# A change to a kernel

A Trainium2 kernel in raw Bass. Each change is traced through the code before it is run; then its result is given, and at the end why.

## The inputs

From the reference program:

~~~python
kernel_name = 'mk_adaln_d1_jaxref_r4_b4c9d0'
~~~

The reference program's inputs, by name, type and shape:

~~~text
L0_attn_x: float32 [1, 4096, 256]
L0_attn_Wq: float32 [256, 256]
L0_attn_bq: float32 [256]
L0_attn_Wk: float32 [256, 256]
L0_attn_bk: float32 [256]
L0_attn_Wv: float32 [256, 256]
L0_attn_bv: float32 [256]
L0_attn_Wo: float32 [256, 256]
L0_attn_bo: float32 [256]
L0_ffn_gate_w: float32 [256, 8]
L0_ffn_gate_b: float32 [8]
L0_ffn_W1: float32 [8, 256, 1024]
L0_ffn_b1: float32 [8, 1024]
L0_ffn_W2: float32 [8, 1024, 256]
L0_ffn_b2: float32 [8, 256]
L0_c: float32 [1, 256]
L0_wmod: float32 [256, 1536]
~~~

## The kernel

This version passes the check below. Parts that the changes do not touch are left out, as marked.

~~~python
from contextlib import ExitStack
import concourse.bass as bass
from concourse import mybir
ALU = mybir.AluOpType
ACT = mybir.ActivationFunctionType
AX = mybir.AxisListType
F32 = mybir.dt.float32
F32R = mybir.dt.float32r
BF16 = mybir.dt.bfloat16
U32 = mybir.dt.uint32
I32 = mybir.dt.int32
P = 128
S = 4096
D = 256
KD = D // P
H = 16
HD = D // H
GH = 4
G = H // GH
NT = S // P
C = 512
NC = S // C
CB = C // P
TERMS = 6
ROWS = TERMS * HD
STACK = ROWS + 3
PARTS = 3 * HD
E = 8
FF = 1024 // P
TILES = (2 * S + E * (P - 1)) // P
# ... lines 31 to 39 left out
LOADS = 4
K_TERM = [0, 0, 0, 1, 1, 2]
Q_TERM = [0, 1, 2, 0, 1, 0]
# ... lines 43 to 51 left out
def load_stack(eng, to, parts, order, heads, tokens, done, rows=STACK):
    for row, of, n in stack_runs(order, rows):
        eng.dma_start(to[row:row + n], parts[of:of + n, heads, tokens]).then_inc(done, 16)
class Tally:
    def __init__(self, sem, base=0):
        self.sem, self.base, self.n = sem, base, 0
# ... lines 58 to 62 left out
def attention_inputs(nc, dram, keep):
    with ExitStack() as ctx:
        def sb(name, shape, dt):
            return ctx.enter_context(nc.sbuf_tensor(name, shape, dt))
        def psum(name, shape, dt):
            return ctx.enter_context(nc.psum_tensor(name, shape, dt))
        def sem(name):
            return ctx.enter_context(nc.semaphore(name))
        ident, gates, v, mod_cols = keep["ident"], keep["gates"], keep["v"], keep["mod_cols"]
# ... lines 72 to 116 left out
        x_in = [sem(f"x_in_{n}") for n in range(LOADS)]
# ... lines 118 to 130 left out
        turned = sem("turned")
# ... lines 132 to 171 left out
        def _(pool):
# ... lines 173 to 194 left out
            for w, high, low in ((wk_turned, wk_high, wk_low), (wq_turned, wq_high, wq_low)):
                nc.gpsimd.tensor_tensor(low[:], w[:], high[:], ALU.subtract).then_inc(pool_step, 1)
            pool.wait_ge(pool_step, 10 + 2 * KD)
        @block.scalar
        def _(act):
# ... lines 200 to 209 left out
            nc.scalar.activation(silu[:, 0, :], ccol[:], ACT.Exp, scale=-1.0).then_inc(c_exp, 1)
# ... lines 211 to 213 left out
            nc.scalar.copy(mod_raw[:], ps_turn[:, 0, 0:8]).then_inc(act_step, 1)
            nc.scalar.copy(gate_raw[:], ps_k[:, 0, :].rearrange("p (a d) -> p a d", a=2)).then_inc(act_step, 1)
            act.wait_ge(var_ready, 1)
            nc.scalar.activation(std[:], var[:], ACT.Sqrt, bias=eps[:, 0:1]).then_inc(std_ready, 1)
# ... lines 218 to 220 left out
            def normalise(c):
                u = c % 2
                if c >= 2:
                    act.wait_ge(turned, c - 1)
                for j in range(CB):
                    t = c * CB + j
                    nc.scalar.activation(xn[:, u, j, :], x[:, t, :], ACT.Identity, scale=rstd[:, t:t + 1],
                                         bias=shift[:, t:t + 1]).then_inc(xn_ready, 1)
            def modulate(c):
                u = c % 2
                if c >= 2:
                    act.wait_ge(v_ready, c - 1)
                act.wait_ge(turned, c + 1)
                for k in range(KD):
                    nc.scalar.activation(hT_high[:, u, k, :], ps_turn[:, k, :], ACT.Identity,
                                         scale=mod_cols[:, 2 + k:3 + k],
                                         bias=mod_cols[:, k:k + 1]).then_inc(high_ready, 1)
                for k in range(KD):
                    nc.scalar.activation(hT[:, u, k, :], ps_turn[:, k, :], ACT.Identity,
                                         scale=mod_cols[:, 2 + k:3 + k],
                                         bias=mod_cols[:, k:k + 1]).then_inc(h_ready, 1)
            def keep_one(c, n, full, ps, scale, bias):
# ... lines 243 to 245 left out
                for m in range(KD):
                    nc.scalar.activation(full[:, m, :], ps[:, m, :], ACT.Identity, scale=scale,
                                         bias=bias[:, m:m + 1]).then_inc(kq_kept, 1)
# ... lines 249 to 259 left out
        def _(pe):
# ... lines 261 to 276 left out
            def turn(c):
# ... lines 278 to 285 left out
                last.then_inc(turned, 1)
            def project(c, n_out, w_high, w_low, ps):
# ... lines 288 to 291 left out
                for m in range(KD):
                    cols = slice(m * P, (m + 1) * P)
# ... lines 294 to 318 left out
        def _(dve):
# ... lines 320 to 326 left out
            nc.vector.tensor_tensor(silu[:, 3, :], silu[:, 2, :], ccol[:], ALU.mult).then_inc(silu_ready, 1)
            dve.wait_ge(silu_ready, 1)
            dve.wait_ge(pool_step, 2)
            for k in range(KD):
                nc.vector.tensor_scalar(silu_rows[:, k, :], ones[:], silu[:, 3, k:k + 1], None,
                                        ALU.mult).then_inc(rows_ready, 1)
            for n in range(LOADS):
                dve.wait_ge(x_in[n], 16)
                with dve.Fori(n * NT // LOADS, (n + 1) * NT // LOADS) as t:
                    nc.vector.bn_stats(stats[:, bass.ds(t, 1), :].rearrange("p a s -> p (a s)"),
                                       x[:, bass.ds(t, 1), :].rearrange("p a d -> p (a d)")).then_inc(stats_ready, 1)
# ... lines 338 to 345 left out
            nc.vector.scalar_tensor_tensor(out=var[:], in0=dev2[:], scalar=0.25, in1=m2d[:], op0=ALU.mult,
                                           op1=ALU.add).then_inc(var_ready, 1)
# ... lines 348 to 350 left out
            nc.vector.scalar_tensor_tensor(out=shift[:], in0=mean2[:], scalar=-0.5, in1=rstd[:], op0=ALU.mult,
                                           op1=ALU.mult).then_inc(norm_ready, 1)
# ... lines 353 to 364 left out
            nc.vector.scalar_tensor_tensor(out=gates[:], in0=gate_sign[:], scalar=-1.0, in1=gate_size[:],
                                           op0=ALU.add, op1=ALU.mult).then_inc(cols_ready, 1)
            dve.wait_ge(w_in, 16 * 6)
            def split(c, n, full, parts, kept):
                u = c % 2
                dve.wait_ge(kq_kept, (2 * c + n + 1) * KD)
                if c >= 2:
                    dve.wait_ge(kept[u], 16 * (c // 2))
# ... lines 373 to 378 left out
                nc.vector.tensor_tensor(parts[:, u, 2], full[:], parts[:, u, 1],
                                        ALU.subtract).then_inc(parts_ready, 1)
            def split_low(c):
# ... lines 382 to 385 left out
                nc.vector.tensor_tensor(hT_low[:, 0], hT[:, u], hT_high[:, u], ALU.subtract).then_inc(low_ready, 1)
            rows = bv_rows[:].rearrange("p (h d) -> p h d", h=H)
            split_low(0)
            for c in range(NC):
# ... lines 390 to 394 left out
                nc.vector.tensor_tensor(v[:, c * CB:(c + 1) * CB, :, 0:HD],
                                        ps_v[:].rearrange("p j (h d) -> p j h d", h=H),
                                        rows.unsqueeze(1).to_broadcast([P, CB, H, HD]),
                                        ALU.add).then_inc(v_kept, 1)
# ... lines 399 to 404 left out
def score_shifts(nc, dram, keep):
    with ExitStack() as ctx:
        def sb(name, shape, dt):
            return ctx.enter_context(nc.sbuf_tensor(name, shape, dt))
        def psum(name, shape, dt):
            return ctx.enter_context(nc.psum_tensor(name, shape, dt))
        def sem(name):
            return ctx.enter_context(nc.semaphore(name))
        ident = keep["ident"]
# ... lines 414 to 418 left out
        SETS = H * NT // P
# ... lines 420 to 435 left out
        rest = sb("sh_rest", [P, SETS, P], F32)
# ... lines 437 to 453 left out
        turned = sem("sh_turned")
# ... lines 455 to 457 left out
        def load(eng, n, name):
            for part in range(TOKEN_PARTS):
                for m in range(KD):
                    of = dram[name][0:HD, m * HH:(m + 1) * HH, part * W:(part + 1) * W]
                    eng.dma_start(high[n][:, m, part * W:(part + 1) * W], of.rearrange("d h s -> h d s")
                                  ).then_inc(high_in[n][part], 16)
# ... lines 464 to 496 left out
        def _(pe):
# ... lines 498 to 518 left out
            nc.tensor.transpose(ps_small[0:H, 0:P], longest[:], ident[:]).then_inc(small_ready, 1)
# ... lines 520 to 526 left out
            ins.then_inc(turned, 1)
            pe.wait_ge(shift_ready, 2)
            nc.tensor.transpose(ps_small[0:1, 2 * P:3 * P], widest[:], ident[:]).then_inc(small_ready, 1)
        @block.vector
        def _(dve):
            dve.wait_ge(high_in[0][0], 16 * KD)
            dve.wait_ge(pool_step, 4)
            for m in range(KD):
                nc.vector.tensor_tensor(first_keys[:, m],
                                        high[0][:, m, 0:FIRST_KEYS].unsqueeze(1).to_broadcast([P, HH, FIRST_KEYS]),
                                        own[:].unsqueeze(2).to_broadcast([P, HH, FIRST_KEYS]),
                                        ALU.mult).then_inc(keys_ready, 1)
# ... lines 539 to 551 left out
            nc.vector.scalar_tensor_tensor(out=bound2[:], in0=ps_norm[1][:], scalar=SLACK * SLACK,
                                           in1=longest[:].unsqueeze(2).to_broadcast([P, H, NT]),
                                           op0=ALU.mult, op1=ALU.mult).then_inc(bound2_ready, 1)
# ... lines 555 to 559 left out
            nc.vector.tensor_scalar(shift[:], width[:], -1.0, None, ALU.mult).then_inc(shift_ready, 1)
# ... lines 561 to 565 left out
            dve.wait_ge(turned, 1)
# ... lines 567 to 570 left out
            nc.vector.tensor_copy(parts[:, 1], rest[:]).then_inc(parts_ready, 1)
            dve.wait_ge(parts_ready, 2)
            nc.vector.tensor_tensor(parts[:, 2], rest[:], parts[:, 1], ALU.subtract).then_inc(parts_ready, 1)
# ... lines 574 to 581 left out
def row_maxima(nc, dram, keep):
    with ExitStack() as ctx:
        def sb(name, shape, dt):
            return ctx.enter_context(nc.sbuf_tensor(name, shape, dt))
        def psum(name, shape, dt):
            return ctx.enter_context(nc.psum_tensor(name, shape, dt))
        def sem(name):
            return ctx.enter_context(nc.semaphore(name))
        ident, ident_bf, mask = keep["ident"], keep["ident_bf"], keep["mask_qk"]
# ... lines 591 to 593 left out
        Q_IN = 16 * len(stack_runs(Q_TERM, ROWS))
        CUT = 5
        k_rows = sb("mx_k_rows", [ROWS, GH, S], BF16)
        q_rows = sb("mx_q_rows", [ROWS, GH, C], BF16)
# ... lines 598 to 605 left out
        q_in = sem("mx_q_in")
        scored = sem("mx_scored")
        reduced = sem("mx_reduced")
        joined = sem("mx_joined")
        turned = sem("mx_turned")
# ... lines 611 to 621 left out
        def _(sp):
            sp.sem_inc(stored, 16)
            needed = sp.value_load(keep["too_wide"][0:1, 0:1], min_val=0, max_val=1)
            with sp.If(needed > 0):
                with sp.Fori(0, G) as g:
                    with sp.Fori(0, NC) as tile:
                        r = g * NC + tile
                        sp.wait_ge(turned, r + 1)
# ... lines 630 to 635 left out
                            to = dram["q_parts"][PARTS + part, bass.ds(g * GH, GH), bass.ds(tile * C, C)]
# ... lines 637 to 640 left out
        def _(pe):
            pe.sem_inc(turned, 1)
            needed = pe.value_load(keep["too_wide"][0:1, 0:1], min_val=0, max_val=1)
            with pe.If(needed > 0):
                with pe.Fori(0, G) as g:
                    def tile_scores(tile, last):
                        base = pe.snap(g * GROUP_UNITS + units_before(tile))
                        r = g * NC + tile
                        pe.wait_ge(q_in, r * Q_IN + Q_IN)
                        pe.wait_ge(k_in, r * K_IN + K_IN)
                        unit = 0
                        for h in range(GH):
                            for j in range(CB):
# ... lines 654 to 663 left out
                                ins.then_inc(scored, 1)
                                unit += 1
                        if not last:
                            for h in range(GH):
# ... lines 668 to 671 left out
                                nc.tensor.matmul(out, ident_bf[:], mask[:], start=False, stop=True).then_inc(scored, 1)
                                unit += 1
                        if not isinstance(tile, int) or tile > 0:
                            with pe.Fori(0, tile) as kc:
                                for u in range(U):
                                    pe.wait_ge(reduced, base + kc * U + (unit + u + 1))
                                    h, j = u // CB, u % CB
                                    nc.tensor.matmul(ps[:, (unit + u) % BANKS, :], q_rows[:, h, j * P:(j + 1) * P],
                                                     k_rows[:, h, bass.ds(kc * C, C)], start=True,
                                                     stop=True).then_inc(scored, 1)
                        pe.wait_ge(joined, g * GROUP_JOINS + joins_before(tile) + tile * 2 + (0 if last else 2))
                        pe.wait_ge(cut, r * CUT + 1)
                        nc.tensor.transpose(ps_turn[:, 0:P], best[:], ident[:]).then_inc(turned, 1)
                    over_tiles(pe, tile_scores)
        @block.vector
        def _(dve):
# ... lines 688 to 690 left out
            with dve.If(needed > 0):
                with dve.Fori(0, G) as g:
                    def tile_maxima(tile, last):
# ... lines 694 to 696 left out
                        dve.wait_ge(turned, r + 1)
                        unit = 0
                        for h in range(GH):
                            for j in range(CB):
                                dve.wait_ge(scored, base + (unit + 1))
# ... lines 702 to 705 left out
                        if not last:
                            for h in range(GH):
                                dve.wait_ge(scored, base + (unit + 1))
# ... lines 709 to 714 left out
                        if not isinstance(tile, int) or tile > 0:
                            with dve.Fori(0, tile) as kc:
                                dve.wait_ge(joined, joins + kc * 2 + (0 if last else 2))
                                for u in range(U):
                                    dve.wait_ge(scored, base + kc * U + (unit + u + 1))
# ... lines 720 to 723 left out
                        dve.wait_ge(turned, r + 2)
# ... lines 725 to 737 left out
def attention(nc, dram, keep):
    with ExitStack() as ctx:
        def sb(name, shape, dt):
            return ctx.enter_context(nc.sbuf_tensor(name, shape, dt))
        def psum(name, shape, dt):
            return ctx.enter_context(nc.psum_tensor(name, shape, dt))
        def sem(name):
            return ctx.enter_context(nc.semaphore(name))
        ident, v, mixed = (keep[n] for n in ("ident", "v", "mixed"))
        CT = 32
        BANKS = 3
        WIDE = BANKS * C
        RING = 6
        LAG = 3
        TILE_COUNT = G * NC
# ... lines 753 to 759 stand in the diff
        warm = sb("at_warm", [P, 1], F32)
        zeros = sb("at_zeros", [P, CT], F32)
        ps_s = psum("at_scores", [P, 2, WIDE], F32)
# ... lines 763 to 769 stand in the diff
        q_there = sem("at_q_there")
        pv_done = sem("at_pv_done")
        masked = sem("at_masked")
        out_read = sem("at_out_read")
        turned = sem("at_turned")
        inverted = sem("at_inverted")
        normed = sem("at_normed")
        def tile_steps(tile):
            steps = []
            edges = [j for j in (2, 4, 3) if tile * CB + j < NT]
            column = 0
            for j in edges:
                width = C - (j - 1) * P
                steps.append([tile * CB + j, C - width, 0 if j == 2 else 1, 0 if j == 2 else column, width])
                column += 0 if j == 2 else GH * width
            for n, kb in enumerate([tile * CB + 1] + [b for b in range(tile * CB + 1)]):
                steps.append([kb, 0, 2, n * GH * C, C])
            return steps
# ... lines 788 to 793 left out
        def chunk_base(g, tile):
            return g * group_chunks + sum(chunks_of[:tile])
# ... lines 796 to 807 left out
        def edge_runs(tile, n):
            runs = []
            for i, step in enumerate(tiles[tile]):
# ... lines 811 to 817 left out
                    + sum(masks_of[tile][:n + 1]))
        block = ctx.enter_context(nc.Block())
        @block.sync
        def _(sp):
            def load_keys(g):
                half = g % 2
                load_stack(sp, k_rows[:, half * GH * S:(half + 1) * GH * S].rearrange("r (h s) -> r h s", h=GH),
# ... lines 825 to 846 stand in the diff
                    while done < width:
                        at = column + done
                        part = min(width - done, C - at % C)
                        q = q_at + h * C + first + done
                        k = k_at + h * S + kb * P
                        for b in range(0, P, CT):
                            ins = nc.tensor.matmul(ps_s[b:b + CT, c % 2, at:at + part], k_rows[:, k + b:k + b + CT],
                                                   q_rows[:, q:q + part], start=True, stop=True)
                        done += part
                ins.then_inc(scored, 1)
            def product(g, tile, i):
# ... lines 858 to 862 left out
                if kb > tile * CB:
                    pe.wait_ge(masked, masks_upto(g, tile, place(step, GH - 1)[0]))
# ... lines 865 to 871 left out
            def transposes(r):
# ... lines 873 to 877 left out
                ins.then_inc(turned, 1)
# ... lines 879 to 883 left out
            def products(upto):
                while pv[0] < G:
                    g, tile, i = pv
                    if chunk_base(g, tile) + place(tiles[tile][i], GH - 1)[0] >= upto:
# ... lines 888 to 890 left out
                    if pv[2] == len(tiles[tile]):
                        pv[1:] = [tile + 1, 0]
                        if tile + 1 == NC:
                            pv[0:2] = [g + 1, 0]
            turn = 0
            for c, (g, tile, n) in enumerate(order):
# ... lines 897 to 903 stand in the diff
                    turn += 1
                products(c - LAG + 1)
            for upto in range(len(order) - LAG + 1, len(order) + 1):
                pe.wait_ge(exped, upto + 1)
                products(upto)
            transposes(turn)
        @block.gpsimd
        def _(pool):
            for c, (g, tile, n) in enumerate(order):
                for k, (column, spacing, count) in enumerate(edge_runs(tile, n)):
# ... lines 914 to 925 left out
        def _(act):
            nc.scalar.activation(warm[:], ident[:, 0:1], ACT.Exp).then_inc(exped, 1)
            for c, (g, tile, n) in enumerate(order):
                act.wait_ge(scored, c + 1)
# ... lines 930 to 937 left out
        def _(dve):
# ... lines 939 to 941 left out
            for r in range(TILE_COUNT):
                g, tile = r // NC, r % NC
                dve.wait_ge(pv_done, step_base(g, tile) + len(tiles[tile]))
                if r > 0:
                    dve.wait_ge(turned, r)
                nc.vector.tensor_copy(out_T[:], ps_o[:]).then_inc(out_read, 1)
                dve.wait_ge(turned, r + 1)
# ... lines 949 to 952 left out
                nc.vector.tensor_tensor(to.rearrange("p j (h d) -> p j h d", h=GH), heads[:, :, :, 0:HD],
                                        inv[:].unsqueeze(3).to_broadcast([P, CB, GH, HD]),
                                        ALU.mult).then_inc(normed, 1)
def route(nc, dram, keep):
    with ExitStack() as ctx:
        def sb(name, shape, dt):
            return ctx.enter_context(nc.sbuf_tensor(name, shape, dt))
        def psum(name, shape, dt):
            return ctx.enter_context(nc.psum_tensor(name, shape, dt))
        def sem(name):
            return ctx.enter_context(nc.semaphore(name))
        ident, gates, mod_cols, mixed = (keep[n] for n in ("ident", "gates", "mod_cols", "mixed"))
# ... lines 965 to 1011 left out
        owner = sb("rt_owner", [P, TILES + 1], F32)
# ... lines 1013 to 1019 left out
        x_in = [sem(f"rt_x_in_{u}") for u in range(2)]
# ... lines 1021 to 1035 left out
        x_turned = sem("rt_x_turned")
        h_kept = sem("rt_h_kept")
        scored = sem("rt_scored")
# ... lines 1039 to 1048 left out
        ends_ready = sem("rt_ends_ready")
        ends_cleared = sem("rt_ends_cleared")
        bias_ready = sem("rt_bias_ready")
        x_v = dram["x"].rearrange("a (t p) d -> p (a t) d", p=P)
        block = ctx.enter_context(nc.Block())
        def pairs(eng, body, begin, end):
            with eng.Fori(begin, end) as it:
# ... lines 1056 to 1062 stand in the diff
        def _(sp):
            def store_sum(c):
                chunk = bass.ds(c * CB, CB)
                sp.dma_start(sum_v[:, chunk, :], mixed[:, chunk, :]).then_inc(x_stored, 16)
            def load(c, u, it):
                chunk = bass.ds(c * CB, CB)
                sp.wait_ge(m_turned, c + 1)
                sp.dma_start(m_now[:, u], mixed[:, chunk, :]).then_inc(m_in[u], 16)
                sp.wait_ge(sum_ready, c + 1)
# ... lines 1072 to 1081 stand in the diff
                             dram["W2"][e].rearrange("e (f p) d -> p (e f) d", p=P)
                             ).then_inc(keep["weights_in"], 16)
            def load_more(c, u, it):
                load(c, u, it)
                load_w2(c)
            for u in range(2):
                load_more(u, u, 0)
            pairs(sp, load_more, 1, PAIRS // 2)
            pairs(sp, load, PAIRS // 2, PAIRS)
            sp.dma_start(keep["b2"][:], dram["b2"].rearrange("(a e) d -> a e d", a=1).partition_broadcast(P)
                         ).then_inc(keep["weights_in"], 16)
# ... lines 1093 to 1095 left out
            sp.dma_start(dram["sums"][S:S + P, :], zeros[:, 0:D]).then_inc(x_stored, 16)
            sp.wait_ge(ends_ready, 1)
            for e in range(E):
                end = sp.value_load(end_int[0:1, e:e + 1], min_val=e * QROWS, max_val=e * QROWS + S)
                sp.dma_start(dram["queue"][bass.ds(end, P), :], zeros[:]).then_inc(ends_cleared, 16)
# ... lines 1101 to 1106 left out
        def _(pool):
# ... lines 1108 to 1127 left out
            nc.gpsimd.tensor_tensor(bo_gated[:], bo_gated[:], gates[:, 0, :], ALU.mult).then_inc(pool_step, 1)
            pool.wait_ge(pool_step, 11)
            def add_bias(c, u, it):
                pool.wait_ge(x_in[u], it * 16 + 16)
                nc.gpsimd.tensor_tensor(x_now[:, u], x_now[:, u],
                                        bo_gated[:].unsqueeze(1).to_broadcast([P, CB, D]),
                                        ALU.add).then_inc(x_biased, 1)
# ... lines 1135 to 1153 left out
        def _(pe):
            pe.wait_ge(w_in, 16 * 5)
            nc.tensor.transpose(ps_t[:, 0, 0:E * FF], b1_rows[:], ident[0:E * FF, 0:E * FF]).then_inc(b1_turned, 1)
# ... lines 1157 to 1159 left out
            pe.sem_inc(scored, 1)
            pe.wait_ge(pool_step, 11)
            def project(c, u, it):
                pe.wait_ge(m_in[u], it * 16 + 16)
# ... lines 1164 to 1176 left out
            def score_chunk(c, u):
# ... lines 1178 to 1183 left out
                ins.then_inc(x_turned, 1)
# ... lines 1185 to 1190 left out
                ins.then_inc(scored, 1)
# ... lines 1192 to 1215 left out
        def _(act):
# ... lines 1217 to 1222 left out
            act.dma_start(b1_rows[:], dram["b1"].rearrange("e (f p) -> (e f) p", p=P)).then_inc(w_in, 16)
            act.wait_ge(b1_turned, 1)
            nc.scalar.copy(keep["b1"][:], ps_t[:, 0, 0:E * FF]).then_inc(bias_ready, 1)
# ... lines 1226 to 1232 left out
            def keep_turned(c):
                act.wait_ge(m_turned, c + 3)
                act.wait_ge(projected, c + 1)
                nc.scalar.copy(aT[:], ps_a[:]).then_inc(a_kept, 1)
            def normalise(c, u, it):
                act.wait_ge(var_ready, c + 1)
                nc.scalar.activation(std[:], mean_var[:, :, 1], ACT.Sqrt, bias=eps[:, 0:1]).then_inc(std_ready, 1)
                act.wait_ge(norm_ready, c + 1)
                if not isinstance(it, int) or it > 0:
                    act.wait_ge(scattered[u], it * SCATTERS)
                for j in range(CB):
                    nc.scalar.activation(xs[:, u, j, 0:D], mixed[:, bass.ds(c * CB + j, 1), :].rearrange("p a d -> p (a d)"),
                                         ACT.Identity, scale=rstd[:, j:j + 1],
                                         bias=shift[:, j:j + 1]).then_inc(xs_ready, 1)
                act.wait_ge(x_turned, c + 1)
                act.wait_ge(scored, c + 1)
                for k in range(KD):
                    ins = nc.scalar.activation(hT[:, k, :], ps_t[:, k, :], ACT.Identity,
                                               scale=mod_cols[:, 6 + k:7 + k], bias=mod_cols[:, 4 + k:5 + k])
# ... lines 1252 to 1263 left out
        def _(dve):
# ... lines 1265 to 1272 left out
            def sum_chunk(c, u):
                step = Tally(dve_step, c * STEPS + first)
                dve.wait_ge(projected, c + 2)
                nc.vector.tensor_tensor(gated[:], ps_o[:], gates[:, 0, :].unsqueeze(1).to_broadcast([P, CB, D]),
                                        ALU.mult).then_inc(o_read, 1)
# ... lines 1278 to 1280 left out
                nc.vector.tensor_tensor(chunk, gated[:], x_now[:, u], ALU.add).then_inc(sum_ready, 1)
# ... lines 1282 to 1296 left out
                nc.vector.scalar_tensor_tensor(out=shift[:], in0=mean_var[:, :, 0], scalar=-1.0, in1=rstd[:],
                                               op0=ALU.mult, op1=ALU.mult).then_inc(norm_ready, 1)
                assert step.n == STEPS
            def route_chunk(c, u):
# ... lines 1301 to 1305 left out
                dve.wait_ge(scored, c + 2)
                nc.vector.tensor_tensor(score[:], ps_g[:, 0:CB * E].rearrange("p (j e) -> p j e", e=E),
                                        gate_b[:].unsqueeze(1).to_broadcast([P, CB, E]),
                                        ALU.add).then_inc(score_kept, 1)
# ... lines 1310 to 1385 left out
            step.inc(nc.vector.tensor_scalar(keep["owner"][:], owner[0:1, :], -1.0, None, ALU.add))
            step.inc(nc.vector.tensor_scalar(keep["owner_of"][:], owner[:], -1.0 - E, None, ALU.add))
            step.inc(nc.vector.tensor_tensor(begun[0:1], begun[0:1],
                                             offset_step[:].unsqueeze(1).to_broadcast([1, TILES + 1, E]), ALU.mult))
            step.wait(dve)
            step.inc(nc.vector.tensor_reduce(row[:], begun[0:1], AX.X, ALU.add))
            step.wait(dve)
            step.inc(nc.vector.scalar_tensor_tensor(out=row[:], in0=tile_no[0:1, :], scalar=float(P), in1=row[:],
                                                    op0=ALU.mult, op1=ALU.subtract))
            step.wait(dve)
            step.inc(nc.vector.tensor_scalar(keep["row_of_tile"][:], row[:], queue_end[0:1, E - 1:E], None, ALU.min))
            step.wait(dve)
def experts(nc, dram, keep):
    with ExitStack() as ctx:
        def sb(name, shape, dt):
            return ctx.enter_context(nc.sbuf_tensor(name, shape, dt))
        def psum(name, shape, dt):
# ... lines 1403 to 1410 stand in the diff
        sign = sb("ex_sign", [P, 1], F32)
        padding = sb("ex_padding", [P, 1], F32)
        lead = sb("ex_lead", [P, TILES], F32)
        grown = sb("ex_grown", [P, TILES], F32)
        den = sb("ex_den", [P, 1], F32)
# ... lines 1416 to 1421 stand in the diff
        ps_x = psum("ex_ps_x", [P, C], F32)
        ps_h = [psum(f"ex_ps_h_{i}", [P, C], F32) for i in range(HALVES)]
        ps_hT = psum("ex_ps_hT", [P, FF, P], F32)
# ... lines 1425 to 1430 stand in the diff
        h_copied = [sem(f"ex_h_copied_{i}") for i in range(HALVES)]
        h_turned = sem("ex_h_turned")
        rectified = sem("ex_rectified")
        out_done = sem("ex_out_done")
        y_ready = sem("ex_y_ready")
        y_added = sem("ex_y_added")
        meta_step = sem("ex_meta_step")
        meta_read = sem("ex_meta_read")
        grown_ready = sem("ex_grown_ready")
# ... lines 1440 to 1473 stand in the diff
                pool.indirect_dma_start(dram["sums"],
                                        bass.IndirectOffsetOnAxis(ap=answer_to[:, tile:tile + 1], axis=0),
                                        y[:, tile % 2, :], None, compute_op=ALU.add).then_inc(y_added, 16)
            pool.wait_ge(y_added, 16 * TILES)
        @block.tensor
        def _(pe):
            def turn_rows(tile, u, loads):
                pe.wait_ge(x_in[u], loads * 16)
                pe.wait_ge(xT_ready, tile + 1)
# ... lines 1483 to 1499 stand in the diff
                pe.wait_ge(rectified, tile * FF + FF)
                for f in range(FF):
                    ins = nc.tensor.transpose(ps_hT[:, f, :], h[:, f * P:(f + 1) * P], ident[:])
                ins.then_inc(h_turned, 1)
            def second_layer(tile, u):
                e = pe.value_load(owner[0:1, bass.ds(tile, 1)], min_val=0, max_val=E - 1)
                pe.wait_ge(rectified, tile * FF + 2 * FF)
                pe.wait_ge(y_ready, tile + 1)
                for f in range(FF):
                    ins = nc.tensor.matmul(ps_y[u][:, 0:D], hT[:, f, :],
# ... lines 1510 to 1532 stand in the diff
                nc.scalar.activation(grown[:, bass.ds(tile, 1)], lead[:, bass.ds(tile, 1)],
# ... lines 1534 to 1556 stand in the diff
                row = x_tile[:, u, :]
                step.inc(nc.vector.tensor_scalar(sign[:], row[:, FIRST:FIRST + 1], owner_of[:, bass.ds(tile, 1)], 2.0,
                                                 ALU.is_equal, ALU.mult))
                step.inc(nc.vector.tensor_scalar(padding[:], row[:, TOKEN:TOKEN + 1], 0.0, spill[:, 0:1],
                                                 ALU.is_equal, ALU.mult))
                step.wait(dve)
                step.inc(nc.vector.scalar_tensor_tensor(out=lead[:, bass.ds(tile, 1)], in0=sign[:], scalar=-1.0,
                                                        in1=row[:, APART:APART + 1], op0=ALU.add, op1=ALU.mult))
                nc.vector.scalar_tensor_tensor(out=answer_to[:, bass.ds(tile, 1)], in0=padding[:], scalar=-1.0,
                                               in1=row[:, TOKEN:TOKEN + 1], op0=ALU.add,
                                               op1=ALU.add).then_inc(meta_read, 1)
                dve.wait_ge(meta_read, tile + 1)
                assert step.n == META
            def copy_hidden(tile):
                dve.wait_ge(hidden[1], tile + 1)
                nc.vector.tensor_copy(h[:, C:2 * C], ps_h[1][:]).then_inc(h_copied[1], 1)
            SHARE = 3
            def answer(tile, u):
                e = dve.value_load(owner[0:1, bass.ds(tile, 1)], min_val=0, max_val=E - 1)
                step = Tally(share_step, tile * SHARE)
                dve.wait_ge(grown_ready, tile + 1)
                step.inc(nc.vector.tensor_scalar_add(den[:], grown[:, bass.ds(tile, 1)], 1.0))
# ... lines 1579 to 1585 stand in the diff
                step.wait(dve)
# ... lines 1587 to 1610 stand in the diff
        dram[name] = nc.dram_tensor(name, (PARTS + STACK - ROWS, H, S), BF16).ap()
    dram["queue"] = nc.dram_tensor("queue", (E * QROWS, WIDTH), F32).ap()
    dram["sums"] = nc.dram_tensor("sums", (S + P, D), F32).ap()
    with ExitStack() as outer:
        def kept(ctx, name, shape, dt):
            keep[name] = ctx.enter_context(nc.sbuf_tensor("kept_" + name, shape, dt))
        keep = {"weights_in": outer.enter_context(nc.semaphore("weights_in"))}
        kept(outer, "ident", [P, P], F32)
        kept(outer, "gates", [P, 2, D], F32)
        kept(outer, "mod_cols", [P, 8], F32)
        kept(outer, "mixed", [P, NT, D], F32)
        with ExitStack() as inner:
            kept(inner, "ident_bf", [P, P], BF16)
            kept(inner, "mask_qk", [P, P], BF16)
            keep["k_in"] = inner.enter_context(nc.semaphore("k_in"))
            kept(inner, "too_wide", [1, 1], I32)
            kept(inner, "v", [P, NT, H, HD + 1], F32)
            attention_inputs(nc, dram, keep)
            kept(inner, "k_rows", [STACK, 2 * GH * S], BF16)
# ... lines 1630 to 1636 stand in the diff
        kept(outer, "owner_of", [P, TILES + 1], F32)
        kept(outer, "spill", [P, 1], F32)
        kept(outer, "owner", [1, TILES + 1], I32)
        kept(outer, "row_of_tile", [1, TILES + 1], I32)
        route(nc, dram, keep)
        experts(nc, dram, keep)
INPUTS = {
    "x": "L0_attn_x", "Wq": "L0_attn_Wq", "bq": "L0_attn_bq", "Wk": "L0_attn_Wk", "bk": "L0_attn_bk",
    "Wv": "L0_attn_Wv", "bv": "L0_attn_bv", "Wo": "L0_attn_Wo", "bo": "L0_attn_bo",
    "gate_w": "L0_ffn_gate_w", "gate_b": "L0_ffn_gate_b", "W1": "L0_ffn_W1", "b1": "L0_ffn_b1",
    "W2": "L0_ffn_W2", "b2": "L0_ffn_b2", "c": "L0_c", "wmod": "L0_wmod",
# ... lines 1648 to 1653 left out
    arrays, dram = {}, {}
# ... lines 1655 to 1657 left out
        dram[name] = nc.dram_tensor(f"in_{name}", a.shape, mybir.dt.from_np(a.dtype), kind="ExternalInput").ap()
# ... lines 1659 to 1661 left out
~~~

## The check

Each version is built for the chip and then run in the instruction-level simulator with its race detector on. The run must end, and the outputs must be finite and agree with the reference within bounds. A version can fail by a data race, a semaphore race, a deadlock, NaN or inf, wrong values, a read of memory that it has not written, or a refusal by the build. The simulator fills memory that was never written with NaN and refuses most reads of bytes that still belong to an earlier tile. The race detector takes semaphore waits and drains, with what follows from them, as order. Queue order serves between TensorE's matmuls and transposes, except in the row-tile case below; on another engine it does not order a compute instruction's write after an earlier compute instruction's read, whatever the distance. It also counts as data races, when nothing orders them, two engines on one PSUM bank and 32-partition quadrant, reads included; two matmuls from different row tiles of one tiling mode into one bank and quadrant; and two Pool instructions in which different Q7 cores both read or both write the same 16 partitions, the cores being counted from each operand's start partition. A wait on an engine's compute instruction covers its earlier compute instructions. Most reads of SBUF or PSUM bytes last written under another tensor's name are refused, padding included.

## Change 1, to the kernel above

~~~diff
--- before.py
+++ after.py
@@ -753,7 +753,8 @@
         K_IN = 16 * len(stack_runs(K_TERM))
         Q_IN = 16 * len(stack_runs(Q_TERM))
         k_rows = keep["k_rows"]
-        q_rows = sb("at_q_rows", [STACK, 2 * GH * C], BF16)
+        Q_BUFFERS = 3
+        q_rows = sb("at_q_rows", [STACK, Q_BUFFERS * GH * C], BF16)
         probs = sb("at_probs", [P, RING, WIDE], F32)
         out_T = sb("at_out_T", [P, C], F32)
         inv = sb("at_inv", [P, CB, GH], F32)
@@ -763,7 +764,7 @@
         ps_o = psum("at_out", [P, C], F32)
         ps_t = psum("at_turn", [P, CB, P], F32)
         k_in = keep["k_in"]
-        q_in = sem("at_q_in")
+        q_in = [sem(f"at_q_in_{u}") for u in range(Q_BUFFERS)]
         ready = sem("at_ready")
         scored = sem("at_scored")
         exped = sem("at_exped")
@@ -825,22 +826,25 @@
                            dram["k_parts"], K_TERM, slice(g * GH, (g + 1) * GH), slice(0, S), k_in)
             for r in range(TILE_COUNT):
                 g, tile = r // NC, r % NC
-                half = r % 2
-                if r >= 2:
-                    sp.wait_ge(turned, r - 1)
-                load_stack(sp, q_rows[:, half * GH * C:(half + 1) * GH * C].rearrange("r (h s) -> r h s", h=GH),
-                           dram["q_parts"], Q_TERM, slice(g * GH, (g + 1) * GH), slice(tile * C, (tile + 1) * C), q_in)
-                sp.wait_ge(q_in, (r + 1) * Q_IN)
+                u = r % Q_BUFFERS
+                if r >= Q_BUFFERS:
+                    done = r - Q_BUFFERS + 1
+                    sp.wait_ge(scored, chunk_base(done // NC, done % NC))
+                load_stack(sp, q_rows[:, u * GH * C:(u + 1) * GH * C].rearrange("r (h s) -> r h s", h=GH),
+                           dram["q_parts"], Q_TERM, slice(g * GH, (g + 1) * GH), slice(tile * C, (tile + 1) * C),
+                           q_in[u])
                 if tile == 3 and g + 1 < G:
                     sp.wait_ge(k_in, (g + 1) * K_IN)
                     load_keys(g + 1)
             sp.wait_ge(k_in, G * K_IN)
+            for u in range(Q_BUFFERS):
+                sp.wait_ge(q_in[u], Q_IN * len(range(u, TILE_COUNT, Q_BUFFERS)))
         @block.tensor
         def _(pe):
             def scores(g, tile, n, c):
                 if c >= 2:
                     pe.wait_ge(exped, c - 1 + 1)
-                k_at, q_at = (g % 2) * GH * S, ((g * NC + tile) % 2) * GH * C
+                k_at, q_at = (g % 2) * GH * S, ((g * NC + tile) % Q_BUFFERS) * GH * C
                 for i, h, column in pieces(tile, n):
                     kb, first, _, _, width = tiles[tile][i]
                     done = 0
@@ -897,7 +901,8 @@
                 if n == 0:
                     if tile == 0:
                         pe.wait_ge(k_in, (g + 1) * K_IN)
-                    pe.wait_ge(q_in, (g * NC + tile + 1) * Q_IN)
+                    r = g * NC + tile
+                    pe.wait_ge(q_in[r % Q_BUFFERS], (r // Q_BUFFERS + 1) * Q_IN)
                 scores(g, tile, n, c)
                 if n == LAG + 1 and c > LAG + 1:
                     transposes(turn)
@@ -1056,7 +1061,6 @@
                 for u in range(2):
                     body(it * 2 + u, u, it)
         PAIRS = NC // 2
-        W1_SHARE = E // NC
         SCATTERS = CB * 2 * 16
         sum_v = dram["sums"][0:S].rearrange("(t p) d -> p t d", p=P)
         @block.sync
@@ -1072,10 +1076,6 @@
                 sp.dma_start(x_now[:, u], x_v[:, chunk, :]).then_inc(x_in[u], 16)
                 if not isinstance(it, int) or it > 0:
                     store_sum(c - 2)
-                share = bass.ds(c * W1_SHARE, W1_SHARE)
-                sp.dma_start(keep["w1"][:, share].rearrange("p e k f -> p (e k) f"),
-                             dram["W1"][share].rearrange("e (k p) f -> p (e k) f", p=P)
-                             ).then_inc(keep["weights_in"], 16)
             def load_w2(e):
                 e = bass.ds(e, 1)
                 sp.dma_start(keep["w2"][:, e].rearrange("p e f d -> p (e f) d"),
@@ -1403,8 +1403,8 @@
             return ctx.enter_context(nc.psum_tensor(name, shape, dt))
         def sem(name):
             return ctx.enter_context(nc.semaphore(name))
-        ident, mod_cols, w1, w2, b1, b2, owner = (
-            keep[n] for n in ("ident", "mod_cols", "w1", "w2", "b1", "b2", "owner"))
+        ident, mod_cols, w2, b1, b2, owner = (
+            keep[n] for n in ("ident", "mod_cols", "w2", "b1", "b2", "owner"))
         HALVES = FF * P // C
         gates, owner_of, spill = keep["gates"], keep["owner_of"], keep["spill"]
         x_tile = sb("ex_x_tile", [P, 2, WIDTH], F32)
@@ -1416,6 +1416,11 @@
         share = sb("ex_share", [P, 1], F32)
         answer_to = sb("ex_answer_to", [P, TILES], U32)
         xT = sb("ex_xT", [P, KD, P], F32)
+        xT_high = sb("ex_xT_high", [P, KD, P], F32R)
+        xT_low = sb("ex_xT_low", [P, KD, P], F32R)
+        w1 = sb("ex_w1", [P, 2, KD, FF * P], F32)
+        w1_high = sb("ex_w1_high", [P, 2, KD, FF * P], F32R)
+        w1_low = sb("ex_w1_low", [P, 2, KD, FF * P], F32R)
         h = sb("ex_h", [P, FF * P], F32)
         hT = sb("ex_hT", [P, FF, P], F32)
         y = sb("ex_y", [P, 2, D], F32)
@@ -1425,6 +1430,11 @@
         ps_y = [psum(f"ex_ps_y_{u}", [P, C], F32) for u in range(2)]
         x_in = [sem(f"ex_x_in_{u}") for u in range(2)]
         w2_in = sem("ex_w2_in")
+        w1_in = [sem(f"ex_w1_in_{u}") for u in range(2)]
+        w1_rounded = sem("ex_w1_rounded")
+        w1_rest = [sem(f"ex_w1_rest_{k}") for k in range(KD)]
+        xT_full = sem("ex_xT_full")
+        xT_rounded = sem("ex_xT_rounded")
         x_turned = sem("ex_x_turned")
         xT_ready = sem("ex_xT_ready")
         hidden = [sem(f"ex_hidden_{i}") for i in range(HALVES)]
@@ -1440,34 +1450,48 @@
         share_step = sem("ex_share_step")
         out_stored = sem("ex_out_stored")
         block = ctx.enter_context(nc.Block())
-        def over_queue(eng, body, done=0):
-            with eng.Fori(done, (TILES - 1) // 2) as it:
-                for u in range(2):
-                    body(it * 2 + (u + 1), (u + 1) % 2, it)
         @block.sync
         def _(sp):
             sp.sem_inc(x_turned, 2)
             def load(tile, u):
                 sp.wait_ge(x_turned, tile + 1)
-                if not isinstance(tile, int) or tile >= 2:
+                if tile >= 2:
                     sp.wait_ge(meta_read, tile - 1)
                 row = sp.value_load(keep["row_of_tile"][0:1, bass.ds(tile, 1)], min_val=0, max_val=E * QROWS - P)
                 sp.dma_start(x_tile[:, u, :], dram["queue"][bass.ds(row, P), :]).then_inc(x_in[u], 16)
+            def load_w1(tile, u):
+                if tile >= 2:
+                    for k in range(KD):
+                        sp.wait_ge(w1_rest[k], tile - 1)
+                e = sp.value_load(owner[0:1, bass.ds(tile, 1)], min_val=0, max_val=E - 1)
+                sp.dma_start(w1[:, u], dram["W1"][bass.ds(e, 1)].rearrange("e (k p) f -> p (e k) f", p=P)
+                             ).then_inc(w1_in[u], 16)
+            load_w1(0, 0)
             load(0, 0)
             load(1, 1)
+            load_w1(1, 1)
             for e in range(E - 3, E):
                 sp.dma_start(w2[:, e], dram["W2"][e].rearrange("(f p) d -> p f d", p=P)).then_inc(w2_in, 16)
-            load(2, 0)
-            over_queue(sp, lambda tile, u, it: load(tile, u), done=1)
-            load(TILES, TILES % 2)
-            sp.wait_ge(x_in[TILES % 2], 16 * ((TILES + 1) // 2))
+            for tile in range(2, TILES):
+                load(tile, tile % 2)
+                load_w1(tile, tile % 2)
             sp.wait_ge(y_added, 16 * TILES)
             sp.dma_start(dram["out"].rearrange("a (p t) d -> p (a t d)", p=P),
                          dram["sums"][0:S].rearrange("(p t) d -> p (t d)", p=P)).then_inc(out_stored, 16)
             sp.wait_ge(out_stored, 16)
         @block.gpsimd
         def _(pool):
+            def rest(tile):
+                pool.wait_ge(w1_rounded, tile + 1)
+                if tile >= 2:
+                    pool.wait_ge(hidden[HALVES - 1], tile - 1)
+                nc.gpsimd.tensor_tensor(w1_low[:, tile % 2, 1], w1[:, tile % 2, 1], w1_high[:, tile % 2, 1],
+                                        ALU.subtract).then_inc(w1_rest[1], 1)
+            rest(0)
+            rest(1)
             for tile in range(TILES):
+                if tile + 2 < TILES:
+                    rest(tile + 2)
                 pool.wait_ge(y_ready, tile + 3)
                 if tile > 0:
                     pool.wait_ge(y_added, 16 * tile)
@@ -1483,17 +1507,18 @@
                 for k in range(KD):
                     ins = nc.tensor.transpose(ps_x[:, k * P:(k + 1) * P], x_tile[:, u, k * P:(k + 1) * P], ident[:])
                 ins.then_inc(x_turned, 1)
-            def first_layer(tile):
-                e = pe.value_load(owner[0:1, bass.ds(tile, 1)], min_val=0, max_val=E - 1)
+            def first_layer(tile, u):
                 pe.wait_ge(xT_ready, tile + 2)
+                for k in range(KD):
+                    pe.wait_ge(w1_rest[k], tile + 1)
                 for i in range(HALVES):
                     pe.wait_ge(h_copied[i], tile + 1)
-                    for k in range(KD):
-                        ins = nc.tensor.matmul(ps_h[i][:], xT[:, k, :],
-                                               w1[:, bass.ds(e, 1), k, i * C:(i + 1) * C].rearrange(
-                                                   "p a f -> p (a f)"), start=k == 0, stop=k == KD - 1)
+                    cols = slice(i * C, (i + 1) * C)
+                    for n, (x_part, w) in enumerate(((xT_high, w1_high), (xT_high, w1_low), (xT_low, w1_high))):
+                        for k in range(KD):
+                            ins = nc.tensor.matmul(ps_h[i][:], x_part[:, k, :], w[:, u, k, cols],
+                                                   start=n == 0 and k == 0, stop=n == 2 and k == KD - 1)
                     ins.then_inc(hidden[i], 1)
-                return e
             def turn_hidden(tile):
                 for i in range(HALVES):
                     pe.wait_ge(h_copied[i], tile + 2)
@@ -1510,23 +1535,40 @@
                                            w2[:, bass.ds(e, 1), f, :].rearrange("p a d -> p (a d)"),
                                            start=f == 0, stop=f == FF - 1)
                 ins.then_inc(out_done, 1)
-            pe.wait_ge(keep["weights_in"], 16 * (1 + NC + E - 3))
+            pe.wait_ge(keep["weights_in"], 16 * (1 + E - 3))
             turn_rows(0, 0, 1)
-            first_layer(0)
+            first_layer(0, 0)
             pe.wait_ge(w2_in, 16 * 3)
             turn_rows(1, 1, 1)
             turn_hidden(0)
             def tile_steps(tile, u, it):
-                first_layer(tile)
-                turn_rows(tile + 1, 1 - u, it + 2)
+                first_layer(tile, u)
+                if tile + 1 < TILES:
+                    turn_rows(tile + 1, 1 - u, it + 2)
                 second_layer(tile - 1, 1 - u)
                 turn_hidden(tile)
-            over_queue(pe, tile_steps)
+            for tile in range(1, TILES):
+                tile_steps(tile, tile % 2, (tile - 1) // 2)
             second_layer(TILES - 1, (TILES - 1) % 2)
         @block.scalar
         def _(act):
             act.sem_inc(h_copied[0], 1)
             act.sem_inc(rectified, FF)
+            def round_w1(tile):
+                u = tile % 2
+                act.wait_ge(w1_in[u], (tile // 2 + 1) * 16)
+                if tile >= 2:
+                    act.wait_ge(hidden[HALVES - 1], tile - 1)
+                    for k in range(KD):
+                        act.wait_ge(w1_rest[k], tile - 1)
+                nc.scalar.copy(w1_high[:, u], w1[:, u]).then_inc(w1_rounded, 1)
+            def modulate(tile):
+                act.wait_ge(x_turned, tile + 3)
+                act.wait_ge(xT_ready, tile + 1)
+                for k in range(KD):
+                    ins = nc.scalar.activation(xT[:, k, :], ps_x[:, k * P:(k + 1) * P], ACT.Identity,
+                                               scale=mod_cols[:, 6 + k:7 + k], bias=mod_cols[:, 4 + k:5 + k])
+                ins.then_inc(xT_full, 1)
             def tile_steps(tile):
                 e = act.value_load(owner[0:1, bass.ds(tile, 1)], min_val=0, max_val=E - 1)
                 act.wait_ge(meta_read, tile + 1)
@@ -1534,23 +1576,37 @@
                                      ACT.Exp).then_inc(grown_ready, 1)
                 act.wait_ge(hidden[0], tile + 1)
                 nc.scalar.copy(h[:, 0:C], ps_h[0][:]).then_inc(h_copied[0], 1)
+                if tile + 1 < TILES:
+                    modulate(tile + 1)
+                if tile + 2 < TILES:
+                    round_w1(tile + 2)
                 act.wait_ge(h_turned, tile + 1)
                 for f in range(FF):
                     nc.scalar.activation(hT[:, f, :], ps_hT[:, f, :], ACT.Relu,
                                          bias=b1[:, bass.ds(e * FF + f, 1)]).then_inc(rectified, 1)
-            tile_steps(0)
-            over_queue(act, lambda tile, u, it: tile_steps(tile))
+            round_w1(0)
+            modulate(0)
+            round_w1(1)
+            for tile in range(TILES):
+                tile_steps(tile)
         @block.vector
         def _(dve):
             dve.sem_inc(h_copied[1], 1)
             dve.sem_inc(xT_ready, 1)
             dve.sem_inc(y_ready, 2)
-            def modulate(tile):
-                dve.wait_ge(x_turned, tile + 3)
-                for k in range(KD):
-                    ins = nc.vector.tensor_scalar(xT[:, k, :], ps_x[:, k * P:(k + 1) * P], mod_cols[:, 6 + k:7 + k],
-                                                  mod_cols[:, 4 + k:5 + k], ALU.mult, ALU.add)
-                ins.then_inc(xT_ready, 1)
+            def split_x(tile):
+                dve.wait_ge(xT_full, tile + 1)
+                if tile >= 1:
+                    dve.wait_ge(hidden[HALVES - 1], tile)
+                nc.vector.tensor_copy(xT_high[:], xT[:]).then_inc(xT_rounded, 1)
+                dve.wait_ge(xT_rounded, tile + 1)
+                nc.vector.tensor_tensor(xT_low[:], xT[:], xT_high[:], ALU.subtract).then_inc(xT_ready, 1)
+            def rest(tile):
+                dve.wait_ge(w1_rounded, tile + 1)
+                if tile >= 2:
+                    dve.wait_ge(hidden[HALVES - 1], tile - 1)
+                nc.vector.tensor_tensor(w1_low[:, tile % 2, 0], w1[:, tile % 2, 0], w1_high[:, tile % 2, 0],
+                                        ALU.subtract).then_inc(w1_rest[0], 1)
             META = 3
             def read_meta(tile, u):
                 step = Tally(meta_step, tile * META)
@@ -1579,7 +1635,7 @@
                 step.wait(dve)
                 step.inc(nc.vector.reciprocal(share[:], den[:]))
                 dve.wait_ge(out_done, tile + 1)
-                if not isinstance(tile, int) or tile >= 2:
+                if tile >= 2:
                     dve.wait_ge(y_added, tile * 16 - 16)
                 step.inc(nc.vector.tensor_tensor(y[:, u, :], ps_y[u][:, 0:D],
                                                  b2[:, bass.ds(e, 1), :].rearrange("p a d -> p (a d)"), ALU.add))
@@ -1587,24 +1643,23 @@
                 nc.vector.scalar_tensor_tensor(out=y[:, u, :], in0=y[:, u, :], scalar=share[:, 0:1],
                                                in1=gates[:, 1, :], op0=ALU.mult, op1=ALU.mult).then_inc(y_ready, 1)
                 assert step.n == SHARE
-            modulate(0)
+            split_x(0)
+            rest(0)
             read_meta(0, 0)
             copy_hidden(0)
-            modulate(1)
+            split_x(1)
             read_meta(1, 1)
-            def tile_steps(tile, u, it):
+            rest(1)
+            def tile_steps(tile, u):
                 copy_hidden(tile)
-                modulate(tile + 1)
-                if not isinstance(tile, int) or tile + 1 < TILES:
+                if tile + 1 < TILES:
+                    split_x(tile + 1)
                     read_meta(tile + 1, 1 - u)
+                if tile + 2 < TILES:
+                    rest(tile + 2)
                 answer(tile - 1, 1 - u)
-            for tile in (1, 2):
-                tile_steps(tile, tile % 2, 0)
-            with dve.Fori(1, (TILES - 1) // 2 - 1) as it:
-                for u in range(2):
-                    tile_steps(it * 2 + (u + 1), (u + 1) % 2, it)
-            for tile in (TILES - 2, TILES - 1):
-                tile_steps(tile, tile % 2, 0)
+            for tile in range(1, TILES):
+                tile_steps(tile, tile % 2)
             answer(TILES - 1, (TILES - 1) % 2)
 def adaln_attention_experts(nc, dram):
     for name in ("k_parts", "q_parts"):
@@ -1630,7 +1685,6 @@
             score_shifts(nc, dram, keep)
             row_maxima(nc, dram, keep)
             attention(nc, dram, keep)
-        kept(outer, "w1", [P, E, KD, FF * P], F32)
         kept(outer, "w2", [P, E, FF, D], F32)
         kept(outer, "b1", [P, E * FF], F32)
         kept(outer, "b2", [P, E, D], F32)
~~~

### Trace

1. Hunks in order.
- `q_rows` goes from 2 to 3 buffers, and `q_in` becomes three semaphores.
- SP's query loads now wait on `scored` instead of `turned`, and `q_at` and PE's `q_in` wait use `% Q_BUFFERS`.
- Route drops `W1_SHARE` and the w1 loads that counted on `weights_in`.
- Experts drops the kept `w1`. It adds `xT_high/low`, a two-slot `w1`, `w1_high`, `w1_low`, and the semaphores `w1_in[2]`, `w1_rounded`, `w1_rest[2]`, `xT_full`, `xT_rounded`.
- SP loses `over_queue` and gains `load_w1`. Pool gains `rest` for k=1.
- PE's `first_layer` takes six matmuls per half, and `weights_in` is re-counted.
- ACT gains `round_w1` and `modulate`. DVE gains `split_x` and `rest` for k=0, with unrolled loops.
- Kept `w1` leaves the outer allocation.

2. Query buffers. NC = 8 and TILE_COUNT = 32. At r=3, u=0 and `done`=1, so SP waits `scored >= chunk_base(0, 1)`, which is all chunks of tile 0, the last user of buffer 0. At r=11, `done`=9, so tiles 0 to 8 are scored and buffer 2 (tile 8) is free. At r=31, `done`=29, so tile 28 is scored and 28 % 3 = 1 = 31 % 3. TensorE matmuls complete in program order, so the count covers every read of the buffer.

3. Can one `q_in[u]` count mix two loads? The next load on u needs scores of tile r-3, and PE scored that tile only after `pe.wait_ge(q_in[r % Q_BUFFERS], (r // Q_BUFFERS + 1) * Q_IN)`. The full count had therefore arrived. The Trainium skill's DMA page warns about two DMAs in flight sharing a semaphore; within one load the wait is for the whole sum, so that hazard does not arise. The final waits use 11, 11 and 10 loads, which add up to 32.

4. Do the key halves lose a guard with `turned` gone? At r = 8g+3 SP has waited for scores through tile 8g, so every chunk of group g-1 is scored and half (g+1)%2 is no longer read by `scores`.

5. `weights_in`. The old count was 1 + NC + E-3, with one w1 share for each of eight `load` calls. Dropping exactly NC leaves 1 + 5. One of the w2 loads is in lines left out; the w2 and b2 part is untouched.

6. Space. Kept `w1` was 8*2*1024*4 = 64 KiB per partition. The new tensors are 3*16 + 2 = 50 KiB, so experts shrinks. Attention grows by 4 KiB; its visible large tensors (v 34 KiB, k_rows 64, mixed 32, probs 36, q_rows 12, out_T 2) come to about 180 KiB against roughly 208.

7. xT path. ACT's `modulate(t)` waits `x_turned >= t+3` (2 preset + turns 0..t) and `xT_ready >= t+1` (preset 1 + splits 0..t-1), so ps_x is full and xT is free. `split_x(t)` waits `xT_full >= t+1` and, for t>=1, `hidden[1] >= t`, which means the first layer of t-1 has read the parts. The subtract waits on `xT_rounded`, as the Vector page requires for a same-engine read after write. PE's `turn_rows(t)` waits `xT_ready >= t+1`, which follows `modulate(t-1)`'s read of ps_x. All are ordered. Operands: the Pool and DVE subtracts are SBUF only, all starting at partition 0.

8. w1 slot reuse, taking each `rest` as called once per tile. `load_w1(t)` waits `w1_rest[k] >= t-1`. `round_w1(t)` waits `w1_in[t%2]`, `hidden[1] >= t-1` and the same rests. `rest(t)` waits `w1_rounded >= t+1` and `hidden[1] >= t-1`. PE waits both `w1_rest[k] >= tile+1`. That protocol closes only if both engines make every call, so the calls have to be counted.

9. TILES = (8192 + 8*127)//128 = 9208//128 = 71, so the tiles are 0..70. Pool calls `rest(0)`, `rest(1)`, then in its loop from tile 0 `rest(tile + 2)`: 2, 3, ..., 70. That is 71 increments of `w1_rest[1]`. ACT calls `round_w1(0)`, `round_w1(1)`, then from tile 0 `round_w1(tile + 2)`: also 71.

10. DVE calls `rest(0)` after `split_x(0)` and `rest(1)` after `read_meta(1, 1)`. Its loop is `for tile in range(1, TILES): tile_steps(tile, tile % 2)`, with `rest(tile + 2)` inside. The first trip, tile 1, calls `rest(3)`. Is `rest(2)` called elsewhere? Tile 0's step is written out by hand as `copy_hidden(0)`, `split_x(1)`, `read_meta(1, 1)`, followed by `rest(1)`. The printed hunk runs without a gap through this sequence, and no `rest(2)` is in it. DVE makes calls 0, 1, 3, 4, ..., 70: 70 increments of `w1_rest[0]`.

11. Does it stop at once? PE's `first_layer(2)` waits `w1_rest[0] >= 3`. DVE's third increment is `rest(3)`, in trip 1, needing `w1_rounded >= 4` and `hidden[1] >= 2`. `round_w1(3)` sits in ACT's step 1 after `hidden[0] >= 2` and `modulate(2)`, and needs `w1_rest >= 2` and `load_w1(3)`, which also needs 2. All of these are reachable, so PE goes on.

12. Middle trip, t=30: `first_layer(30)` waits `w1_rest[0] >= 31`, given by `rest(31)` in DVE trip 29. That needs `round_w1(31)` in ACT step 29, which needs `hidden[1] >= 30`, `w1_rest >= 30` and `load_w1(31)`. These follow `first_layer(29)` and DVE's `rest(30)`, so the chain advances, one call ahead. Does the shift open a race? `rest(31)` still waits on `hidden[1] >= 30`, i.e. `first_layer(29)`, the earlier user of slot 1; `load_w1(32)` waits `w1_rest[0] >= 31`, after all earlier DVE reads of slot 0. None opens.

13. Is tile 2 wrong? It reads `w1_low[:, 0, 0]` left by `rest(0)`, initialised bytes under the same name. If tiles 0 and 2 have the same expert, it is even the right remainder; in any case it is finite.

14. Last trips. DVE trip 68 calls `rest(70)`, bringing `w1_rest[0]` to 70. Trip 69 has 71 < 71 false, and so has trip 70. `first_layer(69)` waits >= 70 and passes. `first_layer(70)` waits `w1_rest[0] >= 71`, and no increment remains. PE stops there, so `hidden[1]` never reaches 71. DVE stops in `copy_hidden(70)`, ACT in step 70 on `hidden[0] >= 71`, Pool on `y_ready`, and SP on `y_added >= 16 * 71`.

15. Remaining points. The matmul flags give one start (n=0, k=0) and one stop per half, in its own bank. The removed `load(TILES, ...)` goes together with its SP wait and PE's `tile + 1 < TILES` guard, so those counts agree.

16. Weighing: the absent DVE `rest(2)` leaves `w1_rest[0]` one short on every schedule, and PE waits for ever at the last tile. The stale remainder at tile 2 would show only in an output that is never stored. The forecast is a hang.

Verdict before the run: it deadlocks (chance of passing: 3 in 100).

### Result

The version deadlocked.

~~~text
DeadlockException: Deadlock detected!
simulate(): machine quiescent with 7 timeline(s) still parked — deadlock:
  The program has branches, so an instruction said to be still to come may never run.
  Core 0: PE is stuck at I-30308 (EventSemaphore, just before kernel.py:1519): ex_w1_rest_0 (Sem222) is 70 and must be >= 71. Everything found on this core that adds to it has run; DVE I-38799 (TensorTensor, kernel.py:1608) is the last in program order.
  Core 0: ACT is stuck at I-36016 (TensorCopy, kernel.py:1578): ex_hidden_0 (Sem228) is 70 and must be >= 71. PE I-30314 (Matmult, kernel.py:1519) would add 1, but comes 6 instructions after I-30308, where PE is stuck.
  Core 0: DVE is stuck at I-38862 (TensorCopy, kernel.py:1628): ex_hidden_1 (Sem229) is 70 and must be >= 71. PE I-30321 (Matmult, kernel.py:1519) would add 1, but comes 12 instructions after I-30308, where PE is stuck.
  Core 0: PL is stuck at I-23424 (EventSemaphore, just before kernel.py:1498): ex_y_ready (Sem235) is 71 and must be >= 72. DVE I-38886 (TensorScalarPtr, kernel.py:1643) would add 1, but comes 9 instructions after I-38862, where DVE is stuck; 1 more instruction would add to it.
  Core 0: SP is stuck at I-22864 (DMACopy, kernel.py:1479): ex_y_added (Sem236) is 1104 and must be >= 1136. PL I-23427 (DMACopy, kernel.py:1498) would add 16, but comes 2 instructions after I-23424, where PL is stuck; 1 more instruction would add to it.
~~~

## Trying a fix

Steps 10 and 14 found it: PE's wait for `ex_w1_rest_0` >= 71 meets 70 because DVE makes no `rest(2)`. The repair must supply that call, before trip 1's `rest(3)`, keeping slots and counts in tile order; Pool and ACT need none.

~~~diff
--- before.py
+++ after.py
@@ -1651,4 +1651,5 @@
             read_meta(1, 1)
             rest(1)
+            rest(2)
             def tile_steps(tile, u):
                 copy_hidden(tile)
~~~

DVE now makes 71 calls, and `w1_low[:, 0, 0]` holds tile 2's own remainder. The new call waits for `w1_rounded >= 3` and `hidden[1] >= 1`. ACT's step 0 gives the first after `modulate(1)`, which needs only `split_x(0)` and PE's second turn; `first_layer(0)` gives the second. Neither needs a later DVE instruction, so no cycle arises. The remaining risk is wrong values, which the hang kept from being compared. Chance of passing: 93 in 100.

The patched version passed the check.

The run confirms that 71 DVE calls let every engine finish and that the outputs agree; the patched version was not run on a chip. The patch cures the fault and gives up no part of the change. Calling `rest(0)` to `rest(TILES - 1)` from DVE's loop alone would need the start rewritten. The query buffers passed in the same run, and no run tested them alone.

## Why change 1 failed

The rule is in the code: a wait for 71 on a semaphore that gets 70 increments never ends, so DVE must call `rest` once for each tile. Before the change `w1` was loaded whole and covered by the wait on `weights_in`, so no per-tile count guarded `w1`. A chip would hang too: the hang page of the Trainium skill names unsatisfiable semaphore waits as a cause.

The trace in hindsight. The forecast of a hang was right. Step 10 decided it by listing DVE's calls, and step 14 carried the count to PE's last wait and named where each of the other engines stops. The result bears out step 12's claim that the chain advances one call ahead until the last tile.

In step 14, "Trip 69 has 71 < 71 false, and so has trip 70" fits trip 70 only in its outcome: its test is 72 < 71, also false.

Step 5 left one w2 load to unseen lines. Step 6's sums cover only printed tensors, for attention only the large ones. Step 13's second fault, tile 2 reading an old remainder, is gone in the patched version through the same `rest(2)`.

To carry over. When a loop prefetches for `tile + 2` and its first trips are written out by hand, list the calls each engine makes and compare the total with the last wait; here the engines shared one scheme, but DVE's loop began at 1 and those of Pool and ACT at 0.
